# A change to a kernel

A Trainium2 kernel in Tile for eight cores. Each change is traced through the code before it is run; then its result is given, and at the end why.

## The inputs

From the reference program:

~~~python
kernel_name = 'mk_adaln_ffn_d1_seqx_r4_beae27'
~~~

The reference program's inputs, by name, type and shape, before any split over the cores:

~~~text
x: bfloat16 [8, 256, 512]
cond_2048: bfloat16 [8, 512]
L0_cond_W_emb: bfloat16 [512, 1024]
L0_cond_b_emb: bfloat16 [1024]
L0_cond_g_norm: bfloat16 [512]
L0_cond_W_qkv: bfloat16 [512, 1536]
L0_cond_g_q: bfloat16 [32]
L0_cond_g_k: bfloat16 [32]
L0_cond_W_out: bfloat16 [512, 512]
L0_ffn_norm_w: bfloat16 [512]
L0_ffn_gate_w: bfloat16 [32, 512]
L0_ffn_w13: bfloat16 [32, 512, 512]
L0_ffn_w2: bfloat16 [32, 256, 512]
L0_ffn_shared_gate_w: bfloat16 [512, 256]
L0_ffn_shared_up_w: bfloat16 [512, 256]
L0_ffn_shared_down_w: bfloat16 [256, 512]
~~~

## The kernel

This version passes the check below. Parts that the changes do not touch are left out, as marked.

~~~python
from concourse import bass, mybir
from concourse.masks import make_identity
from concourse.kernels.custom_comms.operand import get_peer_info
from concourse.libnrt import PhysicalAddress
from concourse.replica_groups import logical_to_physical_core_id
from concourse.kernels.custom_comms.mesh import tile_mesh_allgather_device
BF = mybir.dt.bfloat16
F32 = mybir.dt.float32
I32 = mybir.dt.int32
AF = mybir.ActivationFunctionType
OP = mybir.AluOpType
AX = mybir.AxisListType
GROUPS = [list(range(8))]
EPS = 1e-6
NE = 32
CAP = 512
NS = 9
BIG = 3.0e38
SAFE = 60.0
def input_shard_spec():
    b = ("core_a", "core_b", "hbm")
    return {"x": (b, None, None), "cond_2048": (b, None)}
def kernel(tc, ins, outs):
    nc = tc.nc
    out = outs[0]
    pid = nc.vector.partition_id()
    pe, act, dve, pool, sp = nc.tensor, nc.scalar, nc.vector, nc.gpsimd, nc.sync
    with tc.sbuf_pool(name="c", bufs=1) as c, tc.sbuf_pool(name="w", bufs=2) as w:
        vecs = c.tile([18, 128], BF, name="vecs")
        x_sb = c.tile([128, 2, 512], BF, name="x_sb")
# ... lines 31 to 37 stand in the diff
            sp.dma_start(out=vecs[16 + i:17 + i, :].rearrange("o (r d) -> o r d", r=4),
                          in_=ins[nm][:].unsqueeze(0).unsqueeze(0).to_broadcast([1, 4, 32]))
        vec2 = c.tile([4, 128], BF, name="vec2")
        pool.dma_start(out=vec2[:], in_=ins["L0_ffn_norm_w"][:].rearrange("(k p) -> k p", p=128))
        gw = c.tile([32, 512], BF, name="gw")
# ... lines 43 to 52 stand in the diff
        wshd = c.tile([128, 2, 512], BF, name="wshd")
        sp.dma_start(out=wshd[:], in_=ins["L0_ffn_shared_down_w"][:, :].rearrange("(k p) f -> p k f", p=128))
        epsc = c.tile([128, 1], F32, name="epsc")
        dve.memset(epsc[:], EPS)
        act.preload_act_table_set("natural_log_exp_and_others")
        ones = c.tile([128, 128], BF, name="ones")
# ... lines 59 to 71 stand in the diff
        iota = c.tile([128, 32], F32, name="iota")
        pool.iota(iota[:], [[1, 32]], base=0, channel_multiplier=0, allow_small_or_imprecise_dtypes=True)
        iotap = c.tile([128, 1], BF, name="iotap")
        pool.iota(iotap[:], [[0, 1]], base=0, channel_multiplier=1, allow_small_or_imprecise_dtypes=True)
        iotaq = c.tile([128, 1], BF, name="iotaq")
        pool.iota(iotaq[:], [[0, 1]], base=-32, channel_multiplier=1, allow_small_or_imprecise_dtypes=True)
        back = c.tile([128, 2], BF, name="back")
        pool.iota(back[:], [[-128, 2]], base=256, channel_multiplier=-1, allow_small_or_imprecise_dtypes=True)
        eo1 = c.tile([128, 4, 33], BF, name="eo1")
        pool.memset(eo1[:], 0.0)
        sus = [c.tile([128, 2, 257], BF, name=f"su{i}") for i in range(3)]
        for su in sus:
            dve.memset(su[:, :, 256:257], 0.0)
        ramp = c.tile([128, 16], F32, name="ramp")
        dve.memset(ramp[:, 0:8], 1.0 / 128)
        dve.memset(ramp[:, 8:16], 0.0)
        before = c.tile([128, 8], BF, name="before")
        dve.tensor_copy(out=before[:], in_=ramp[:, bass.ds(8 - pid, 8)])
        vau = c.tile([128, 2, 16, 33], BF, name="vau")
        dve.memset(vau[:, :, :, 32:33], 1.0)
        lg = c.tile([128, 2, 36], F32, name="lg")
        dve.memset(lg[:, :, 32:36], BIG)
        S = c.tile([128, 2, 32], BF, name="S")
# ... lines 95 to 102 stand in the diff
        cols = c.tile([128, 22], F32, name="cols")
        with tc.psum_pool(name="pa", bufs=2) as pa:
            def tq(shape=(128, 2, 256), dt=F32):
                return pa.tile(list(shape), dt, tag="pq", name="pq")
            def sm(shape, dt=F32):
                return pa.tile(list(shape), dt, tag="sm", name="sm")
            warm = pa.tile([128, 512], F32, tag="po", name="warm", bufs=1)
            wr = w.tile([128, 512], BF, name="wr", bufs=1)
            dve.memset(wr[:], 0.0)
            for i in range(9):
                pe.matmul(warm[:], ones[:], wr[:], start=True, stop=True)
            pv = sm((128, 18), BF)
            pe.transpose(pv[:], vecs[:], ident[0:18, 0:18])
# ... lines 116 to 126 stand in the diff
                scr = w.tile([128, 512], BF, name="scr")
# ... lines 128 to 134 stand in the diff
            pxts = []
            for k in range(4):
                if k % 2 == 0:
                    pxt = pa.tile([128, 2, 256], BF, tag="sc", name="pxt", bufs=3)
                    pxts.append(pxt)
                for t in range(2):
                    pe.transpose(pxt[:, k % 2, 128 * t:128 * t + 128], xn[:, t, 128 * k:128 * k + 128], ident[:])
            pss = sm((128, 8))
            for m in (4, 5, 6, 7, 0, 1, 2, 3):
                for k in range(4):
# ... lines 145 to 151 stand in the diff
            dve.scalar_tensor_tensor(out=gs[:], in0=ss[:, 0:4], scalar=1.0, in1=cols[:, 12:16], op0=OP.add, op1=OP.mult)
            xnT = c.tile([128, 4, 256], BF, name="xnT")
            for k in (0, 2, 1, 3):
                src = pxts[k // 2][:, k % 2, :]
                if k >= 2:
                    act.activation(out=xnT[:, k, :], in_=src, func=AF.Identity, scale=gs[:, k:k + 1], bias=ss[:, 4 + k:5 + k])
# ... lines 158 to 244 stand in the diff
            dve.tensor_mul(out=gn[:], in0=pg[:], in1=cols[:, 18:22].unsqueeze(2).to_broadcast([128, 4, 32]))
            gh = c.tile([128, 4, 2, 32], BF, name="gh")
# ... lines 247 to 275 stand in the diff
            dve.tensor_single_scalar(out=unsafe[:], in_=pun[:], scalar=0.0, op=OP.is_gt)
            flag = nc.values_load(unsafe[0:1, 0:1], min_val=0, max_val=1)
            with tc.If(flag > 0):
                mx = c.tile([128, 2, 16], F32, name="mx")
                for h in range(16):
                    hh = slice(32 * (h % 4), 32 * (h % 4) + 32)
                    pm = tq()
                    for t in range(2):
                        pe.matmul(pm[:, t, :], qkn[hh, h // 4, 0, 128 * t:128 * t + 128], qkn[hh, h // 4, 1, :],
                                  start=True, stop=True)
                    dve.reduce_max(out=mx[:, :, h:h + 1], in_=pm[:], axis=AX.X)
                mxr = c.tile([128, 2, 4, 32], BF, name="mxr")
                dve.memset(mxr[:], 0.0)
                for r in range(4):
                    dve.tensor_scalar_mul(out=mxr[:, :, r, 0:16], in0=mx[:], scalar1=-1.0)
                pmt = sm((128, 256), BF)
                for t in range(2):
                    pe.transpose(pmt[:, 128 * t:128 * t + 128], mxr[:, t, :, :].rearrange("p r h -> p (r h)"), ident[:])
# ... lines 294 to 300 stand in the diff
                return ps.tile(list(shape), dt, tag="mm", name="mm")
            psr = mm((128, 2, 32))
            for t in range(2):
                for k in range(4):
                    for z in range(2):
                        pe.matmul(psr[:, t, :], oT[:, k, 128 * t:128 * t + 128], mr[:, k, z, :],
                                  start=(k == 0 and z == 0), stop=(k == 3 and z == 1))
            pops = [mm((128, 2, 256)) for _ in range(2)]
            sq2 = c.tile([128, 4, 256], BF, name="sq2")
            def outproj(j):
                dst = pops[j // 2][:, j % 2, :]
                for k in range(4):
                    pe.matmul(dst, wout[:, k, 128 * j:128 * j + 128], oT[:, k, :], start=(k == 0), stop=False)
                pe.matmul(dst, ident[:], oT[:, j, :], start=False, stop=True)
# ... lines 315 to 321 stand in the diff
            for t in range(2):
                dve.max(out=m8[:, t, :], in_=lg[:, t, :])
            for t in range(2):
                dve.match_replace(out=lr[:, t, :], in_to_replace=m8[:, t, :], in_values=lg[:, t, :], imm_value=-BIG)
            mask = c.tile([128, 2, 32], BF, name="mask")
            dve.tensor_single_scalar(out=mask[:], in_=lr[:, :, 0:32], scalar=-BIG, op=OP.is_equal)
# ... lines 328 to 333 stand in the diff
            actv = c.tile([32, 1], BF, name="actv")
            dve.tensor_single_scalar(out=actv[:], in_=pcb[0:32, 32:33], scalar=0.0, op=OP.is_gt)
            actf = c.tile([32, 1], F32, name="actf")
            dve.tensor_copy(out=actf[:], in_=actv[:])
            cnt = c.tile([128, 32], BF, name="cnt")
            dve.tensor_copy(out=cnt[:], in_=pcb[:, 0:32])
            call = c.tile([128, 8, 32], BF, name="call")
            tile_mesh_allgather_device(tc, call[:], cnt[:], "R p f -> S p R f", replica_groups=GROUPS)
            act.activation(out=sq2[:, 2:4, :], in_=pops[1][:], func=AF.Square)
            pe.matmul(pcb[0:32, 34:35], tri[0:32, 0:32], actv[:], start=True, stop=True)
            dve.tensor_scalar(out=S[0:32, 0, :], in0=iota[0:32, :], scalar1=pcb[0:32, 34:35], scalar2=actf[:],
                              op0=OP.is_equal, op1=OP.mult)
            pe.matmul(pcb[0:1, 36:68], iotap[0:32, :], S[0:32, 0, :], start=True, stop=True)
            pe.matmul(pcb[0:1, 68:69], actv[:], ones[0:32, 0:1], start=True, stop=True)
            pe.matmul(pcb[0:1, 72:104], iotaq[0:32, :], S[0:32, 0, :], start=True, stop=True)
            eid = c.tile([1, 33], I32, name="eid")
            dve.tensor_copy(out=eid[:], in_=pcb[0:1, 36:69])
            eidw = c.tile([1, 32], I32, name="eidw")
            dve.tensor_scalar(out=eidw[:], in0=pcb[0:1, 72:104], scalar1=32.0, scalar2=None, op0=OP.add)
            ld = c.tile([128, 2, 32], F32, name="ld")
            dve.tensor_tensor(out=ld[:], in0=lg[:, :, 0:32], in1=m8[:, :, 4:5].to_broadcast([128, 2, 32]), op=OP.subtract)
            def loadw(eng, src, wp, tag, bufs, name):
                shape, nm = ([128, 4, 512], "L0_ffn_w13") if name == "w13" else ([128, 2, 512], "L0_ffn_w2")
                wt_ = wp.tile(shape, BF, name=name, tag=name + tag, bufs=bufs)
                ereg = src if not isinstance(src, bass.AP) else eng.value_load(src, min_val=0, max_val=NE - 1)
                eng.dma_start(out=wt_[:], in_=ins[nm][bass.ds(ereg, 1), :, :].rearrange("o (k p) f -> p (o k) f", p=128))
                return wt_
            w13s, w2s = [], []
            for j in range(NS):
# ... lines 363 to 385 stand in the diff
                    pe.matmul(ys[t][:], oT[:, k, 128 * t:128 * t + 128], wout[:, k, :], start=(k == 0), stop=False, skip_group_check=True)
            xo = c.tile([128, 2, 512], F32, name="xo")
            pool.tensor_add(out=xo[:], in0=x_sb[:], in1=o_tok[:])
            prk = mm((128, 2, 32))
            for t in range(2):
                if t:
                    pe.matmul(prk[:, 1, :], ones[:], mask[:, 0, :], start=True, stop=False)
                pe.matmul(prk[:, t, :], tri[:], mask[:, t, :], start=not t, stop=False)
                for r in range(8):
                    pe.matmul(prk[:, t, :], before[:, r:r + 1].to_broadcast([128, 128]), call[:, r, :], start=False, stop=(r == 7))
            ee = c.tile([128, 2, 32], F32, name="ee")
            for t in range(2):
                act.activation(out=ee[:, t, :], in_=ld[:, t, :], func=AF.Exp, scale=rht[:, t:t + 1])
            dum = c.tile([1, 2], F32, name="dum")
            act.activation(out=dum[:], in_=ee[0:1, :, 0], func=AF.Silu)
            em = c.tile([128, 2, 32], F32, name="em")
            dve.tensor_mul(out=em[:], in0=ee[:], in1=mask[:])
            den = c.tile([128, 2], F32, name="den")
            dve.reduce_sum(out=den[:], in_=em[:], axis=AX.X)
            rden = c.tile([128, 2, 1], F32, name="rden")
            dve.reciprocal(out=rden[:, :, 0], in_=den[:])
            wt = c.tile([128, 2, 32], F32, name="wt")
            dve.tensor_mul(out=wt[:], in0=em[:], in1=rden[:].to_broadcast([128, 2, 32]))
            dve.scalar_tensor_tensor(out=wkd[:, :, 0:32], in0=prk[:], scalar=float(CAP), in1=wt[:], op0=OP.is_lt, op1=OP.mult)
            dve.scalar_tensor_tensor(out=wkd[:, :, 32:64], in0=prk[:], scalar=float(CAP), in1=wt[:], op0=OP.is_ge, op1=OP.mult)
            star = c.tile([128, 2, 32], BF, name="star")
            dve.scalar_tensor_tensor(out=star[:], in0=prk[:], scalar=float(CAP - 1), in1=mask[:], op0=OP.is_equal, op1=OP.mult)
            def gu_mm(w13):
                pgg, pu = mm((128, 2, 256)), mm((128, 2, 256))
                for p, o in ((pgg, 0), (pu, 256)):
                    for i in range(2):
                        for k in range(4):
                            pe.matmul(p[:, i, :], w13[:, k, o + 128 * i:o + 128 * i + 128], hT[:, k, :], start=(k == 0), stop=(k == 3))
                sg = w.tile([128, 2, 256], F32, name="sg")
                act.activation(out=sg[:], in_=pgg[:], func=AF.Silu)
                return pu, sg
            def silu_up(w13, dst):
                pu, sg = gu_mm(w13)
                dve.tensor_mul(out=dst, in0=pu[:], in1=sg[:])
            a_sh = c.tile([128, 2, 256], BF, name="a_sh")
            pu_sh, sg_sh = gu_mm(wsh)
            pw = mm((128, 256), BF)
            for t in range(2):
                pe.transpose(pw[:, 128 * t:128 * t + 128], wkd[:, t, :], ident[:])
            pse = mm((32, 40))
            for t in range(2):
                pe.matmul(pse[:, 0:1], star[:, t, :], back[:, t:t + 1], start=(t == 0), stop=(t == 1))
            sidx = c.tile([32, 1], BF, name="sidx")
            dve.tensor_scalar(out=sidx[:], in0=pse[:, 0:1], scalar1=-1.0, scalar2=256.0, op0=OP.mult, op1=OP.add)
            wT = c.tile([128, 256], BF, name="wT")
            dve.tensor_copy(out=wT[:], in_=pw[:])
            pe.matmul(pse[0:1, 4:36], sidx[:], S[0:32, 0, :], start=True, stop=True)
            sid = c.tile([1, 32], I32, name="sid")
            dve.tensor_copy(out=sid[:], in_=pse[0:1, 4:36])
            dve.tensor_mul(out=a_sh[:], in0=pu_sh[:], in1=sg_sh[:])
            wds = c.tile([32, 256], BF, name="wds")
            dve.tensor_copy(out=wds[:], in_=wT[32:64, :])
            def weigh(n, js, a, asl):
                su = sus[n % 3]
                pwb = mm((128, 256))
                pe.matmul(pwb[:], S[:, 0, js].to_broadcast([128, 128]), wT[:], start=True, stop=True)
                dve.tensor_mul(out=a, in0=su[:, :, 0:256], in1=pwb[:].unsqueeze(1).to_broadcast([128, 2, 256]))
                sreg = pool.value_load(sid[0:1, js], min_val=0, max_val=256)
                pool.tensor_copy(out=asl, in_=su[:, :, bass.ds(sreg, 1)])
            def star_out(js, w2, asl, peo):
                for k in range(4):
                    for i in range(2):
                        pe.matmul(peo[:, k:k + 1], w2[:, i, 128 * k:128 * k + 128], asl[:, i, :], start=(i == 0), stop=(i == 1))
            def star_reg(js):
                return act.value_load(eidw[0:1, js], min_val=0, max_val=32)
            def star_put(ereg, peo):
                act.copy(out=eo1[:, :, bass.ds(ereg, 1)], in_=peo)
            nact = nc.values_load(eid[0:1, 32:33], min_val=0, max_val=NE)
            with tc.If(nact > NS):
                with tc.For_i(NS, nact, 1) as j:
                    w13 = loadw(sp, eid[0:1, bass.ds(j, 1)], w, "x", 2, "w13")
                    w2 = loadw(sp, eid[0:1, bass.ds(j, 1)], w, "x", 2, "w2")
                    a = w.tile([128, 2, 256], BF, name="ax")
                    asl = w.tile([128, 2, 1], BF, name="asl")
                    silu_up(w13, sus[2][:, :, 0:256])
                    weigh(2, bass.ds(j, 1), a[:], asl[:])
                    pex = mm((128, 4))
                    star_out(bass.ds(j, 1), w2, asl, pex)
                    star_put(star_reg(bass.ds(j, 1)), pex[:].unsqueeze(2))
# ... lines 470 to 477 left out
            for j in range(NS):
                if j == NS - 1:
                    peo = mm((128, EARLY, 4))
                    for i in range(EARLY):
                        star_out(slice(i, i + 1), w2s[i], asls[i], peo[:, i, :])
                silu_up(w13s[j], sus[j % 3][:, :, 0:256])
                if j == NS - 1:
                    for i in range(EARLY):
                        star_put(regs[i], peo[:, i, :].unsqueeze(2))
                weigh(j, slice(j, j + 1), acts[j][:], asls[j][:])
                regs.append(star_reg(slice(j, j + 1)))
            pairs = [(a_sh, wshd)] + [(acts[j], w2s[j]) for j in range(NS)]
            def down(q, lo, hi, c0=0, c1=256, stop=False):
                t, h = q // 2, slice(256 * (q % 2) + c0, 256 * (q % 2) + c1)
# ... lines 492 to 496 left out
            peo = mm((128, NS - EARLY, 4))
            for j in range(EARLY, NS):
                if j == NS - 1:
                    down(0, 0, 4)
                star_out(slice(j, j + 1), w2s[j], asls[j], peo[:, j - EARLY, :])
            for j in range(EARLY, NS):
                star_put(regs[j], peo[:, j - EARLY, :].unsqueeze(2))
# ... lines 504 to 510 left out
            peb = mm((32, 512), BF)
            for k in range(4):
                pe.transpose(peb[:, 128 * k:128 * k + 128], eoT[:, k, 0:32], ident[:])
# ... lines 514 to 519 left out
            yalls = [c.tile([128, 8, b - a], BF, name=f"yall{n}") for n, (t, a, b) in enumerate(pieces)]
            ybs = [c.tile([128, b - a], BF, name=f"yb{n}") for n, (t, a, b) in enumerate(pieces)]
            fix(0, slice(0, 256), True)
            fix(0, slice(256, 512), True)
            fix(1, slice(0, 512), False)
            for n, (t, a, b) in enumerate(pieces):
# ... lines 526 to 530 left out
            with tc.collective(replica_groups=GROUPS, shared_outs=[y[:] for y in yalls], sems=len(pieces)) as cc:
                for arm in tc.SwitchCoreId([mybir.EngineType.Pool, mybir.EngineType.SP]):
# ... lines 533 to 538 left out
                    for q, (t, a, b) in enumerate(pieces):
                        dst = out[:, 128 * t:128 * t + 128, a:b].rearrange("r p f -> p r f")
                        if rank == 0:
                            sp.dma_start(out=dst[:, 0, :], in_=ybs[q][:])
                            cc.wait_inc(cc.sems[q], sum(bin(m).count("1") for m in masks[1:]), acquire=[yalls[q][:]])
                            sp.dma_start(out=dst[:, 1:8, :], in_=yalls[q][:, 1:8, :])
# ... lines 545 to 547 left out
~~~

## The check

Each version is built for the chip and then run in the instruction-level simulator with its race detector on. The run must end, and the outputs must be finite and agree with the reference within bounds. A version can fail by a data race, a semaphore race, a deadlock, NaN or inf, wrong values, a read of memory that it has not written, or a refusal by the build. The simulator fills memory that was never written with NaN and refuses most reads of bytes that still belong to an earlier tile. Tile gives a tile its slot at its first write; tiles of one tag take their slots in the order in which the code first writes them, while other ready work may be reordered; a deadlock over slots is found when the kernel is built.

## Change 1, to the kernel above

~~~diff
--- before.py
+++ after.py
@@ -31,7 +31,8 @@
         sp.dma_start(out=x_sb[:], in_=ins["x"][0].rearrange("(c p) f -> p c f", p=128))
         act.dma_start(out=vecs[0:4, :], in_=ins["cond_2048"][0, :].rearrange("(k p) -> k p", p=128))
         wemb = c.tile([128, 4, 1024], BF, name="wemb")
-        sp.dma_start(out=wemb[:], in_=ins["L0_cond_W_emb"][:, :].rearrange("(k p) f -> p k f", p=128))
+        for o in (512, 0):
+            sp.dma_start(out=wemb[:, :, o:o + 512], in_=ins["L0_cond_W_emb"][:, o:o + 512].rearrange("(k p) f -> p k f", p=128))
         act.dma_start(out=vecs[4:12, :], in_=ins["L0_cond_b_emb"][:].rearrange("(k p) -> k p", p=128))
         act.dma_start(out=vecs[12:16, :], in_=ins["L0_cond_g_norm"][:].rearrange("(k p) -> k p", p=128))
         for i, nm in ((0, "L0_cond_g_q"), (1, "L0_cond_g_k")):
@@ -43,10 +44,11 @@
         pool.dma_start(out=gw[:], in_=ins["L0_ffn_gate_w"][:, :])
         wqkv = c.tile([128, 4, 3, 512], BF, name="wqkv")
         wq_src = ins["L0_cond_W_qkv"][:, :].rearrange("(k p) f -> p k f", p=128)
-        for i in range(3):
+        for i in range(2):
             sp.dma_start(out=wqkv[:, :, i, :], in_=wq_src[:, :, 512 * i:512 * i + 512])
         wout = c.tile([128, 4, 512], BF, name="wout")
         sp.dma_start(out=wout[:], in_=ins["L0_cond_W_out"][:, :].rearrange("(k p) f -> p k f", p=128))
+        sp.dma_start(out=wqkv[:, :, 2, :], in_=wq_src[:, :, 1024:1536])
         wsh = c.tile([128, 4, 512], BF, name="wsh")
         sp.dma_start(out=wsh[:, :, 0:256], in_=ins["L0_ffn_shared_gate_w"][:, :].rearrange("(k p) f -> p k f", p=128))
         sp.dma_start(out=wsh[:, :, 256:512], in_=ins["L0_ffn_shared_up_w"][:, :].rearrange("(k p) f -> p k f", p=128))
@@ -59,13 +61,13 @@
         dve.memset(ones[:], 1.0)
         ident = c.tile([128, 128], BF, name="ident")
         make_identity(nc, ident[:])
-        selw = c.tile([128, 144], BF, name="selw")
+        selw = c.tile([128, 28], BF, name="selw")
         dve.memset(selw[:], 0.0)
         for r in range(4):
-            dve.memset(selw[32 * r:32 * r + 32, 16 + r:17 + r], 1.0)
-        def sel(i, j):
-            o = 16 - 8 * i - 4 * j
-            return selw[:, o:o + 128]
+            dve.memset(selw[32 * r:32 * r + 32, 12 + r:13 + r], 1.0)
+        def sel(j, t):
+            o = 12 - 8 * j - 4 * t
+            return selw[:, o:o + 16]
         tri = c.tile([128, 128], BF, name="tri")
         pool.affine_select(out=tri[:], in_=ones[:], pattern=[[1, 128]], compare_op=OP.is_gt, fill=0.0,
                            base=0, channel_multiplier=-1)
@@ -95,8 +97,8 @@
         dve.memset(S[:], 0.0)
         wkd = c.tile([128, 2, 128], BF, name="wkd")
         dve.memset(wkd[:], 0.0)
-        def rsqrt(dst, src, tmp, scale):
-            act.activation(out=tmp, in_=src, func=AF.Ln, bias=epsc[:], scale=scale)
+        def rsqrt(dst, src, n, tmp):
+            act.activation(out=tmp, in_=src, func=AF.Ln, bias=epsc[0:src.shape[0], :], scale=1.0 / n)
             act.activation(out=dst, in_=tmp, func=AF.Exp, scale=-0.5)
         o_tok = c.tile([128, 2, 512], BF, name="o_tok")
         oT = c.tile([128, 4, 256], BF, name="oT")
@@ -116,11 +118,13 @@
             dve.tensor_copy(out=cols[:, 0:18], in_=pv[:])
             condT = c.tile([128, 4], BF, name="condT")
             dve.tensor_copy(out=condT[:], in_=pv[:, 0:4])
-            psb = sm((128, 2, 2, 128), BF)
-            selb = c.tile([128, 2, 2, 128], BF, name="selb")
-            for i in range(2):
-                for j in range(2):
-                    pe.transpose(psb[:, i, j, :], sel(i, j), ident[:])
+            gqk = c.tile([128, 1], F32, name="gqk")
+            dve.scalar_tensor_tensor(out=gqk[:], in0=cols[:, 16:17], scalar=1.0, in1=cols[:, 17:18], op0=OP.mult, op1=OP.mult)
+            psb = sm((16, 2, 2, 128), BF)
+            selb = c.tile([16, 2, 2, 128], BF, name="selb")
+            for j in range(2):
+                for t in range(2):
+                    pe.transpose(psb[:, j, t, :], sel(j, t), ident[:])
             dve.tensor_copy(out=selb[:], in_=psb[:])
             ssq = c.tile([128, 2], F32, name="ssq")
             for t in range(2):
@@ -128,7 +132,7 @@
                 act.activation(out=scr[:], in_=x_sb[:, t, :], func=AF.Square, accum_out=ssq[:, t:t + 1])
             rx = c.tile([128, 2], F32, name="rx")
             lx = c.tile([128, 2], F32, name="lx")
-            rsqrt(rx[:], ssq[:], lx[:], 1.0 / 512)
+            rsqrt(rx[:], ssq[:], 512, lx[:])
             xn = c.tile([128, 2, 512], BF, name="xn")
             for t in range(2):
                 dve.tensor_scalar_mul(out=xn[:, t, :], in0=x_sb[:, t, :], scalar1=rx[:, t:t + 1])
@@ -145,7 +149,7 @@
                     pe.matmul(pss[:, m:m + 1], wemb[:, k, 128 * m:128 * m + 128], condT[:, k:k + 1],
                               start=(k == 0), stop=(k == 3))
             for i in range(6):
-                pe.matmul(warm[:], ones[:], selb[:].rearrange("p i j q -> p (i j q)"), start=True, stop=True)
+                pe.matmul(warm[:], ones[:], xn[:, 0, :], start=True, stop=True)
             ss = c.tile([128, 8], F32, name="ss")
             dve.tensor_add(out=ss[:], in0=pss[:], in1=cols[:, 4:12])
             gs = c.tile([128, 4], F32, name="gs")
@@ -158,87 +162,10 @@
                 else:
                     dve.tensor_scalar(out=xnT[:, k, :], in0=src, scalar1=gs[:, k:k + 1], scalar2=ss[:, 4 + k:5 + k],
                                       op0=OP.mult, op1=OP.add)
-            qkn = c.tile([128, 4, 2, 256], BF, name="qkn")
-            def qk(ms):
-                raws, pr = [], sm((128, 256))
-                for i, m in enumerate(ms):
-                    pq = tq()
-                    for j in range(2):
-                        for k in (0, 2, 1, 3):
-                            pe.matmul(pq[:, j, :], wqkv[:, k, j, 128 * m:128 * m + 128], xnT[:, k, :],
-                                      start=(k == 0), stop=(k == 3))
-                    sq = w.tile([128, 2, 256], BF, name="sq")
-                    raw = w.tile([128, 2, 256], BF, name="raw")
-                    dve.tensor_copy(out=raw[:], in_=pq[:])
-                    act.activation(out=sq[:], in_=pq[:], func=AF.Square)
-                    for j in range(2):
-                        pe.matmul(pr[:], sel(i, j), sq[:, j, :], start=(i == 0 and j == 0), stop=(i == len(ms) - 1 and j == 1))
-                    raws.append(raw)
-                lq = w.tile([128, 256], F32, name="lq")
-                r8 = w.tile([128, 256], BF, name="r8")
-                rsqrt(r8[:], pr[:], lq[:], 1.0 / 32)
-                for i, m in enumerate(ms):
-                    pb = sm((128, 2, 256))
-                    for j in range(2):
-                        pe.matmul(pb[:, j, :], selb[:, i, j, :], r8[:], start=True, stop=True)
-                    for j in range(2):
-                        dve.scalar_tensor_tensor(out=qkn[:, m, j, :], in0=pb[:, j, :], scalar=cols[:, 16 + j:17 + j],
-                                                 in1=raws[i][:, j, :], op0=OP.mult, op1=OP.mult)
-            def vt(t):
-                pvv = pa.tile([128, 512], F32, tag="sc", name="pvv", bufs=3)
-                for k in range(4):
-                    pe.matmul(pvv[:], xnT[:, k, 128 * t:128 * t + 128], wqkv[:, k, 2, :], start=(k == 0), stop=(k == 3))
-                vsrc = pvv[:].rearrange("p (h d) -> p h d", h=16)
-                if t:
-                    act.copy(out=vau[:, t, :, 0:32], in_=vsrc)
-                else:
-                    dve.tensor_copy(out=vau[:, t, :, 0:32], in_=vsrc)
-            def scores(m, guard):
-                es = []
-                for r in range(4):
-                    h = slice(32 * r, 32 * r + 32)
-                    hh = 32 * r + 4 * m + r
-                    psc = pa.tile([128, 2, 256], F32, tag="sc", name="psc", bufs=3)
-                    if guard:
-                        pe.matmul(psc[:], ident[h, hh:hh + 1].to_broadcast([32, 128]),
-                                  negT[h, :].unsqueeze(1).to_broadcast([32, 2, 256]), start=True, stop=False)
-                    for t in range(2):
-                        pe.matmul(psc[:, t, :], qkn[h, m, 1, 128 * t:128 * t + 128], qkn[h, m, 0, :],
-                                  start=not guard, stop=True)
-                    e = w.tile([128, 2, 256], BF, name="e", tag=f"e{r}")
-                    act.activation(out=e[:], in_=psc[:], func=AF.Exp, scale=32.0 ** -0.5)
-                    es.append(e)
-                return es
-            def av(m, es):
-                po = pa.tile([128, 2, 4, 33], F32, tag="po", name="po", bufs=1)
-                for q in range(2):
-                    for r in range(4):
-                        for t in range(2):
-                            pe.matmul(po[:, q, r, :], es[r][:, t, 128 * q:128 * q + 128], vau[:, t, 4 * m + r, :],
-                                      start=(t == 0), stop=(t == 1))
-                rec = w.tile([128, 2, 4, 1], F32, name="rec")
-                dve.reciprocal(out=rec[:], in_=po[:, :, :, 32:33])
-                for q in range(2):
-                    dve.tensor_mul(out=o_tok[:, q, 128 * m:128 * m + 128].rearrange("p (r d) -> p r d", r=4),
-                                   in0=po[:, q, :, 0:32], in1=rec[:, q, :, :].to_broadcast([128, 4, 32]))
-                pt = sm((128, 256), BF)
-                for q in range(2):
-                    pe.transpose(pt[:, 128 * q:128 * q + 128], o_tok[:, q, 128 * m:128 * m + 128], ident[:])
-                dve.tensor_copy(out=oT[:, m, :], in_=pt[:])
-            qk((0, 1))
-            qk((2, 3))
-            es0 = scores(0, False)
-            vt(0)
-            vt(1)
-            es1 = scores(1, False)
-            av(0, es0)
-            es0 = scores(2, False)
-            av(1, es1)
-            es1 = scores(3, False)
-            pv2 = tq((128, 4), BF)
+            pv2 = sm((128, 4), BF)
             pe.transpose(pv2[:], vec2[:], ident[0:4, 0:4])
             dve.tensor_copy(out=cols[:, 18:22], in_=pv2[:])
-            pg = tq((128, 4, 32), BF)
+            pg = sm((128, 4, 32), BF)
             for k in range(4):
                 pe.transpose(pg[:, k, :], gw[:, 128 * k:128 * k + 128], ident[0:32, 0:32])
             gn = c.tile([128, 4, 32], F32, name="gn")
@@ -247,29 +174,150 @@
             dve.tensor_copy(out=gh[:, :, 0, :], in_=gn[:])
             dve.tensor_tensor(out=gh[:, :, 1, :], in0=gn[:], in1=gh[:, :, 0, :], op=OP.subtract)
             woT = c.tile([128, 4, 512], BF, name="woT")
-            for j in range(4):
-                pwt = tq((128, 512), BF)
-                for k in range(4):
-                    pe.transpose(pwt[:, 128 * k:128 * k + 128], wout[:, k, 128 * j:128 * j + 128], ident[:])
-                dve.tensor_copy(out=woT[:, j, :], in_=pwt[:])
-            pM = tq((128, 4, 32))
-            for k in range(4):
-                for j in range(4):
-                    for z in range(2):
-                        pe.matmul(pM[:, k, :], woT[:, j, 128 * k:128 * k + 128], gh[:, j, z, :],
-                                  start=(j == 0 and z == 0), stop=(j == 3 and z == 1))
-            mf = c.tile([128, 4, 32], F32, name="mf")
-            dve.tensor_add(out=mf[:], in0=pM[:], in1=gn[:])
             mr = c.tile([128, 4, 2, 32], BF, name="mr")
-            dve.tensor_copy(out=mr[:, :, 0, :], in_=mf[:])
-            dve.tensor_tensor(out=mr[:, :, 1, :], in0=mf[:], in1=mr[:, :, 0, :], op=OP.subtract)
-            av(2, es0)
-            av(3, es1)
-            gp = c.tile([128, 2], F32, name="gp")
-            dve.tensor_mul(out=gp[:, 0:1], in0=cols[:, 16:17], in1=cols[:, 17:18])
-            dve.tensor_mul(out=gp[:, 1:2], in0=gp[:, 0:1], in1=gp[:, 0:1])
+            def wo_t(jj):
+                pwt = tq((128, 2, 512), BF)
+                for j in range(2):
+                    for k in range(4):
+                        pe.transpose(pwt[:, j, 128 * k:128 * k + 128], wout[:, k, 128 * (2 * jj + j):128 * (2 * jj + j) + 128], ident[:])
+                act.copy(out=woT[:, 2 * jj:2 * jj + 2, :], in_=pwt[:])
+            def router_m():
+                pM = tq((128, 4, 32))
+                for k in range(4):
+                    for j in range(4):
+                        for z in range(2):
+                            pe.matmul(pM[:, k, :], woT[:, j, 128 * k:128 * k + 128], gh[:, j, z, :],
+                                      start=(j == 0 and z == 0), stop=(j == 3 and z == 1))
+                mf = c.tile([128, 4, 32], F32, name="mf")
+                dve.tensor_add(out=mf[:], in0=pM[:], in1=gn[:])
+                dve.tensor_copy(out=mr[:, :, 0, :], in_=mf[:])
+                dve.tensor_tensor(out=mr[:, :, 1, :], in0=mf[:], in1=mr[:, :, 0, :], op=OP.subtract)
+            qkn = c.tile([128, 4, 2, 256], BF, name="qkn")
+            raws = [c.tile([128, 2, 256], BF, name=f"raw{m}") for m in range(4)]
+            sqs = [c.tile([128, 2, 256], BF, name=f"sq{m}") for m in range(4)]
+            def qk(m, j, tag="pq"):
+                pq = pa.tile([128, 256], F32, tag=tag, name="pqh", bufs=3 if tag == "sc" else 2)
+                for k in (0, 2, 1, 3):
+                    pe.matmul(pq[:], wqkv[:, k, j, 128 * m:128 * m + 128], xnT[:, k, :], start=(k == 0), stop=(k == 3))
+                act.activation(out=sqs[m][:, j, :], in_=pq[:], func=AF.Square)
+                return pq
+            def raw(m, j, pq):
+                dve.tensor_copy(out=raws[m][:, j, :], in_=pq[:])
+            def norm(m):
+                ph = sm((16, 128))
+                for j in range(2):
+                    for t in range(2):
+                        pe.matmul(ph[:], sel(j, t), sqs[m][:, j, 128 * t:128 * t + 128], start=(j == 0 and t == 0), stop=(j == 1 and t == 1))
+                lr_ = w.tile([16, 128], F32, name="lr_")
+                rr = w.tile([16, 128], BF, name="rr")
+                rsqrt(rr[:], ph[:], 32, lr_[:])
+                return rr
+            def norm2(m, rr):
+                for j in range(2):
+                    pb = sm((128, 256))
+                    for t in range(2):
+                        pe.matmul(pb[:, 128 * t:128 * t + 128], selb[:, j, t, :], rr[:], start=True, stop=True)
+                    if j == 0:
+                        dve.scalar_tensor_tensor(out=qkn[:, m, 0, :], in0=pb[:], scalar=gqk[:], in1=raws[m][:, 0, :],
+                                                 op0=OP.mult, op1=OP.mult)
+                    else:
+                        dve.tensor_mul(out=qkn[:, m, 1, :], in0=pb[:], in1=raws[m][:, 1, :])
+            def vt(t):
+                pvv = tq((128, 512))
+                for k in range(4):
+                    pe.matmul(pvv[:], xnT[:, k, 128 * t:128 * t + 128], wqkv[:, k, 2, :], start=(k == 0), stop=(k == 3))
+                vsrc = pvv[:].rearrange("p (h d) -> p h d", h=16)
+                if t:
+                    act.copy(out=vau[:, t, :, 0:32], in_=vsrc)
+                else:
+                    dve.tensor_copy(out=vau[:, t, :, 0:32], in_=vsrc)
+            es = {}
+            def score(m, r, guard=False):
+                h = slice(32 * r, 32 * r + 32)
+                hh = 32 * r + 4 * m + r
+                psc = pa.tile([128, 2, 256], F32, tag="sc", name="psc", bufs=3)
+                if guard:
+                    pe.matmul(psc[:], ident[h, hh:hh + 1].to_broadcast([32, 128]),
+                              negT[h, :].unsqueeze(1).to_broadcast([32, 2, 256]), start=True, stop=False)
+                for t in range(2):
+                    pe.matmul(psc[:, t, :], qkn[h, m, 1, 128 * t:128 * t + 128], qkn[h, m, 0, :],
+                              start=not guard, stop=True)
+                e = w.tile([128, 2, 256], BF, name="e", tag=f"e{r}")
+                act.activation(out=e[:], in_=psc[:], func=AF.Exp, scale=32.0 ** -0.5)
+                es[m, r] = e
+            def av(m):
+                po = pa.tile([128, 2, 4, 33], F32, tag="po", name="po", bufs=1)
+                for q in range(2):
+                    for r in range(4):
+                        for t in range(2):
+                            pe.matmul(po[:, q, r, :], es[m, r][:, t, 128 * q:128 * q + 128], vau[:, t, 4 * m + r, :],
+                                      start=(t == 0), stop=(t == 1))
+                rec = w.tile([128, 2, 4, 1], F32, name="rec")
+                dve.reciprocal(out=rec[:], in_=po[:, :, :, 32:33])
+                for q in range(2):
+                    dve.tensor_mul(out=o_tok[:, q, 128 * m:128 * m + 128].rearrange("p (r d) -> p r d", r=4),
+                                   in0=po[:, q, :, 0:32], in1=rec[:, q, :, :].to_broadcast([128, 4, 32]))
+            def av_t(m):
+                pt = sm((128, 256), BF)
+                for q in range(2):
+                    pe.transpose(pt[:, 128 * q:128 * q + 128], o_tok[:, q, 128 * m:128 * m + 128], ident[:])
+                dve.tensor_copy(out=oT[:, m, :], in_=pt[:])
+            with tc.manual_schedule(engines={mybir.EngineType.PE, mybir.EngineType.DVE, mybir.EngineType.Activation}):
+                q0 = qk(0, 0)
+                raw(0, 0, q0)
+                k0 = qk(0, 1)
+                raw(0, 1, k0)
+                q1 = qk(1, 0, "sc")
+                raw(1, 0, q1)
+                r0 = norm(0)
+                k1 = qk(1, 1, "sc")
+                norm2(0, r0)
+                wo_t(0)
+                raw(1, 1, k1)
+                r1 = norm(1)
+                for r in range(3):
+                    score(0, r)
+                norm2(1, r1)
+                wo_t(1)
+                q2 = qk(2, 0)
+                raw(2, 0, q2)
+                score(0, 3)
+                k2 = qk(2, 1)
+                raw(2, 1, k2)
+                score(1, 0)
+                score(1, 1)
+                r2 = norm(2)
+                vt(0)
+                norm2(2, r2)
+                score(1, 2)
+                score(1, 3)
+                vt(1)
+                q3 = qk(3, 0)
+                raw(3, 0, q3)
+                score(2, 0)
+                score(2, 1)
+                k3 = qk(3, 1)
+                raw(3, 1, k3)
+                r3 = norm(3)
+                av(0)
+                score(2, 2)
+                norm2(3, r3)
+                score(2, 3)
+                router_m()
+                av_t(0)
+                av(1)
+                for r in range(3):
+                    score(3, r)
+                av_t(1)
+                av(2)
+                score(3, 3)
+                av_t(2)
+                av(3)
+                av_t(3)
+            gp = c.tile([128, 1], F32, name="gp")
+            dve.tensor_mul(out=gp[:], in0=gqk[:], in1=gqk[:])
             gm = c.tile([128, 1], BF, name="gm")
-            dve.tensor_single_scalar(out=gm[:], in_=gp[:, 1:2], scalar=SAFE * SAFE / 32.0, op=OP.is_gt)
+            dve.tensor_single_scalar(out=gm[:], in_=gp[:], scalar=SAFE * SAFE / 32.0, op=OP.is_gt)
             pun = sm((1, 1))
             pe.matmul(pun[:], gm[:], ones[:, 0:1], start=True, stop=True)
             unsafe = c.tile([1, 1], I32, name="unsafe")
@@ -294,7 +342,10 @@
                 negT = c.tile([128, 256], BF, name="negT")
                 dve.tensor_copy(out=negT[:], in_=pmt[:])
                 for m in range(4):
-                    av(m, scores(m, True))
+                    for r in range(4):
+                        score(m, r, True)
+                    av(m)
+                    av_t(m)
         with tc.psum_pool(name="ps", bufs=6, reuse_waits="tile") as ps, tc.psum_pool(name="py", bufs=1, reuse_waits="tile") as py, \
                 tc.manual_schedule(engines={mybir.EngineType.PE, mybir.EngineType.DVE, mybir.EngineType.Activation}):
             def mm(shape=(128, 512), dt=F32):
@@ -315,7 +366,6 @@
             outproj(0)
             outproj(1)
             act.activation(out=sq2[:, 0:2, :], in_=pops[0][:], func=AF.Square)
-            outproj(2)
             dve.tensor_copy(out=lg[:, :, 0:32], in_=psr[:])
             m8 = c.tile([128, 2, 8], F32, name="m8")
             lr = c.tile([128, 2, 36], F32, name="lr")
@@ -328,6 +378,7 @@
             pcb = mm((128, 112))
             for t in range(2):
                 pe.matmul(pcb[0:32, 32:33], mask[:, t, :], ones[:, 0:1], start=(t == 0), stop=(t == 1))
+            outproj(2)
             for t in range(2):
                 pe.matmul(pcb[:, 0:32], ones[:], mask[:, t, :], start=(t == 0), stop=(t == 1))
             outproj(3)
@@ -363,23 +414,24 @@
                 w13s.append(loadw(sp, eid[0:1, j:j + 1], c, str(j), 1, "w13"))
             for j in range(NS):
                 w2s.append(loadw(sp, eid[0:1, j:j + 1], c, str(j), 1, "w2"))
-            pss2 = mm((128, 256))
-            for k in range(4):
-                pe.matmul(pss2[:], ones[:], sq2[:, k, :], start=(k == 0), stop=(k == 3))
             pst = mm((128, 2))
             for t in range(2):
                 for k in range(4):
                     pe.matmul(pst[:, t:t + 1], sq2[:, k, 128 * t:128 * t + 128], ones[:, 0:1], start=(k == 0), stop=(k == 3))
+            rht = c.tile([128, 2], F32, name="rht")
+            rhtb = c.tile([128, 2], BF, name="rhtb")
+            lht = c.tile([128, 2], F32, name="lht")
+            rsqrt(rhtb[:], pst[:], 512, lht[:])
+            act.activation(out=rht[:], in_=lht[:], func=AF.Exp, scale=-0.5)
+            prh = mm((128, 256))
+            for t in range(2):
+                pe.matmul(prh[:, 128 * t:128 * t + 128], rhtb[:, t:t + 1].to_broadcast([128, 128]), ident[:], start=True, stop=True)
             rhb = c.tile([128, 256], BF, name="rhb")
-            lh = c.tile([128, 256], F32, name="lh")
-            rsqrt(rhb[:], pss2[:], lh[:], 1.0 / 512)
+            act.copy(out=rhb[:], in_=prh[:])
             hT = c.tile([128, 4, 256], BF, name="hT")
             for j in range(4):
                 dve.scalar_tensor_tensor(out=hT[:, j, :], in0=pops[j // 2][:, j % 2, :], scalar=cols[:, 18 + j:19 + j],
                                          in1=rhb[:], op0=OP.mult, op1=OP.mult)
-            rht = c.tile([128, 2], F32, name="rht")
-            lht = c.tile([128, 2], F32, name="lht")
-            rsqrt(rht[:], pst[:], lht[:], 1.0 / 512)
             ys = [py.tile([128, 512], F32, name=f"y{t}") for t in range(2)]
             for t in range(2):
                 for k in range(4):
~~~

### Trace

**1. Hunks in order, no judgement.**
- `wemb` is loaded by two DMAs (columns 512..1023, then 0..511).
- `wqkv` slice 2 is loaded after `wout`.
- `selw` shrinks to 28 columns, and `sel(j, t)` is 16 wide.
- `rsqrt` takes `n` and slices `epsc`.
- `gqk` is new; `psb` and `selb` become 16-partition tiles.
- The warm matmuls read `xn[:, 0, :]`.
- `pv2` and `pg` move to tag "sm", ahead of attention.
- Attention is split into `qk`, `raw`, `norm`, `norm2`, `score`, `av`, `av_t`, `wo_t` and `router_m`, called inside a `tc.manual_schedule` over PE, DVE and Activation. Tags: pq, sm, sc, po, e0..e3, rec, lr_, rr.
- `gp` is one column.
- The guarded branch calls `score`, `av`, `av_t`.
- `outproj(2)` moves later.
- `pss2` goes; `rhtb` and `prh` give `rhb`.

**2. Loads.** Do the split loads cover everything? `wemb` halves at o=512 and o=0 cover 1024 columns. `wqkv` i=0,1 cover 0..1023, and `wq_src[:, :, 1024:1536]` is slice 2. `vt` reads it, and Tile tracks that RAW. Nothing is left unwritten.

**3. Selector geometry.** `o = 12 - 8 * j - 4 * t` gives 12, 8, 4, 0, so the last slice ends at 12+16=28, the width of `selw`. The ones column of row group r is 12+r, which lands in slice column 8j+4t+r. For (0,0) that is r; for (1,1) it is 12+r. Sixteen distinct rows result.

The transpose of [128,16] gives [16,128], matching `psb[:, j, t, :]`. `psb` is 2·2·128·2 = 1024 bytes, which fits one bank.

**4. norm and norm2.** `ph` is [16,128]. The first matmul has start true at (0,0), the last has stop at (1,1). Each of the four adds zero outside its own four rows, so row 8j+4t+r holds the sum of squares for head r, side j, token half t. `epsc[0:16, :]` matches 16 partitions.

In `norm2`, `selb[:, j, t, :]` is [16,128] and `rr` is [16,128]; the output `pb[:, 128t:128t+128]` broadcasts the right row. The two starts write disjoint columns and neither accumulates, so the cleared bits do no harm.

`gqk` puts both gains on the query side. Since k is multiplied only by its rsqrt, the dot product is unchanged. The guard's maximum uses the same `qkn`, so it stays consistent.

**5. PSUM banks of pool pa.** pq 2, sm 2, po 1, sc 3 make 8 banks of 2 KiB, the whole PSUM. `pwt` (128,2,512) BF is 2048 bytes, one bank. `pqh` with tag sc asks bufs=3, matching the others.

First trips on sc: the two `pxt` tiles, then q1 in the third slot, then k1 in the first `pxt` slot once `xnT` k=0,1 are written. Those writes precede the scheduled block. On pq: q0, k0, then `wo_t(0)` in q0's slot; q0's Square and `raw(0, 0, q0)` are both written earlier. No wait points forward here.

**6. The e tiles.** `e = w.tile([128, 2, 256], BF, name="e", tag=f"e{r}")` carries no bufs, so it takes the pool's value from `tc.sbuf_pool(name="w", bufs=2)`. Tag e0 in written order: score(0,0) takes slot 0, score(1,0) takes slot 1, and score(2,0) needs slot 0 again.

Is slot 0 free by then? Its only reader is `av(0)`: `pe.matmul(po[:, q, r, :], es[m, r][:, t, ...]`. The call order is `score(2, 0)`, `score(2, 1)`, `k3 = qk(3, 1)`, `raw(3, 1, k3)`, `r3 = norm(3)`, `av(0)`. The third e0 tile is therefore first written before the first one's reader appears.

The removed code called `av(0, es0)` before `scores(2, False)`, so it never had three live.

**7. Does the forward wait close a cycle?** The block covers PE, DVE and Activation with `manual_schedule`, so each is taken to keep the written order.

- Activation: Exp of score(2,0) writes e0 and waits for all `av(0)` matmuls that read es[0,0] on PE. Behind it on Activation stands Exp of score(2,1), then `act.activation(out=sqs[m][:, j, :], in_=pq[:], func=AF.Square)` for m=3, j=1.
- PE: score(2,0), score(2,1), the four matmuls of `qk(3, 1)`, then `norm(3)`, whose matmuls with j=1 read `sqs[3][:, 1, ...]`. `av(0)` follows.

PE at `norm(3)` needs the Square. The Square is behind Exp(2,0). Exp(2,0) needs `av(0)`. `av(0)` is behind `norm(3)` on PE. The cycle is closed. The same holds with e1 for score(2,1).

**8. Could anything open the cycle?** Were PE free to pull `av(0)` forward, it could run: es[0,*], `vau` from vt(0) and vt(1), and po are all available, as po's warm tile is finished. The manual order forbids exactly that. Were Activation free to run the Square first, `norm(3)` would proceed; Activation is also in the listed set. The Trainium skill on ScalarE's queue ("PSUM — Partial Sum Buffer") states strict FIFO, so issued in written order the Square cannot pass the Exp. No second writer or different tag name relieves e0.

**9. Later trips.** score(3,0) would need slot 1 from `av(1)`, which is written before it; score(3,3) likewise. Only the m=2, r=0 and r=1 calls precede their release; (2,2) and (2,3) follow `av(0)`.

**10. Remaining places.** In `ps`, psr, two pops, pcb, pst and prh occupy six slots where psr, pops, pcb, pss2 and pst did. `prh` = broadcast `rhtb` against `ident`, both BF, giving rhtb[n] in column n on all partitions: the needed `rhb`. `rht` is written before `ee` reads it. `lht` is written inside `rsqrt` before the second Exp. `outproj(2)` still precedes the Square of `pops[1]`. `wo_t(0)`, `wo_t(1)` fill all of `woT` before `router_m`. Operands are legal: no GpSimd touch of PSUM, one PSUM tensor per DVE op.

**11. Weighing.** Arithmetic and bank use hold. The one fault is the slot cycle on tags e0 and e1 across PE and Activation, present in every schedule that respects the written order, and found when slots are assigned at build. The remaining uncertainty is the exact meaning of the manual schedule. The forecast is a deadlock.

Verdict before the run: it deadlocks (chance of passing: 5 in 100).

### Result

The version deadlocked.

~~~text
concourse.bass_interp.DeadlockException: Deadlock detected!
Tile e_478 (needed by I-479, InstActivation from kernel.py::246) is waiting for a slot of tag 'e0' of pool 'w' (bufs=2); all of that tag's slots are held by e_370, e_422.
If the tiles on a line above must be live at the same time, raise bufs= for their tag or give some of them another tag.
Core 0, ins I-484, InstActivation from kernel.py::246 deadlocked waiting for instruction I-479, InstActivation from kernel.py::246 to start in instruction I-484
Core 0, ins I-490, InstActivation from kernel.py::202 deadlocked waiting for instruction I-484, InstActivation from kernel.py::246 to start in instruction I-490
Core 0, ins I-491, InstTensorCopy from kernel.py::205 deadlocked waiting for instruction I-490, InstActivation from kernel.py::202 to complete in instruction I-491
Core 0, ins I-495, InstMatmult from kernel.py::210 deadlocked waiting for instruction I-490, InstActivation from kernel.py::202 to complete in instruction I-495
Core 0, ins I-496, InstMatmult from kernel.py::210 deadlocked waiting for instruction I-490, InstActivation from kernel.py::202 to complete in instruction I-496
Core 0, ins I-496, InstMatmult from kernel.py::210 deadlocked waiting for instruction I-495, InstMatmult from kernel.py::210 to start in instruction I-496
Core 0, ins I-499, InstActivation from kernel.py::101 deadlocked waiting for instruction I-496, InstMatmult from kernel.py::210 to complete in instruction I-499
Core 0, ins I-499, InstActivation from kernel.py::101 deadlocked waiting for instruction I-490, InstActivation from kernel.py::202 to start in instruction I-499
Core 0, ins I-500, InstActivation from kernel.py::102 deadlocked waiting for instruction I-499, InstActivation from kernel.py::101 to complete in instruction I-500
Core 0, ins I-502, InstMatmult from kernel.py::253 deadlocked waiting for instruction I-496, InstMatm
~~~

## Trying a fix

Steps 6 and 7 found this: `e_370` and `e_422` are score(0,0) and score(1,0), holding both `e0` slots, and `e_478` is score(2,0). I-484 is score(2,1)'s Exp, I-490 the Square of `qk(3, 1)`. Tags `e0` and `e1` need three slots; the written order stays.

~~~diff
--- before.py
+++ after.py
@@ -243,5 +243,5 @@
                     pe.matmul(psc[:, t, :], qkn[h, m, 1, 128 * t:128 * t + 128], qkn[h, m, 0, :],
                               start=not guard, stop=True)
-                e = w.tile([128, 2, 256], BF, name="e", tag=f"e{r}")
+                e = w.tile([128, 2, 256], BF, name="e", tag=f"e{r}", bufs=3 if r < 2 else 2)
                 act.activation(out=e[:], in_=psc[:], func=AF.Exp, scale=32.0 ** -0.5)
                 es[m, r] = e
~~~

With three slots, score(2,0) and score(2,1) wait for nothing later; score(3,0) and score(3,1) reuse slots released by `av(0)`. Tags `e2` and `e3` are written a third time only after `av(0)`. The two added slots cost 2 KiB per partition; the printed tiles sum to roughly 190 of 208 KiB, so they likely fit. The other tags release backward in written order. A hidden numerical or space fault remains the main risk. Chance of passing: 87 in 100.

The patched version passed the check.

The pass confirms that a third slot for `e0` and `e1` suffices, in the simulator only, since the patched version was not run on a chip. The patch cures the fault, adds no order and keeps the change whole, for 2048 more bytes per partition. The forecast's "roughly 190" KiB is not a sum of printed tiles alone: it guesses at left-out lines, among them the tiles behind `acts` and `pieces`. Calling `av(0)` before `score(2, 0)` is another place to mend, untested.

## Why change 1 failed

The deciding rule is that a tile waits until a slot of its tag is free; the message states it. The second half of the fault, that the engines keep the written order, comes from `tc.manual_schedule` and shows in the message's "to start" waits. Before the change `av(0, es0)` stood ahead of `scores(2, False)`, so the pool's `bufs=2` was enough.

On a chip. The build stops while the instructions are being ordered, so no program exists and nothing reaches a chip.

The trace in hindsight. Steps 6 and 7 decided it, and both hold. Step 7 takes the kept order as assumed, and step 11 leaves "the exact meaning of the manual schedule" open; the message settles it with its waits between Activation instructions. The pass of the patched version also bears out, for the simulator, steps 2 to 5 and 10 on loads, selectors, banks and the six `ps` slots. Step 7's same cycle for e1 is likely, but no run tested it alone: the message names only e0, and the patch gave both tags a third slot at once.

To carry over. When calls are reordered inside a `tc.manual_schedule`, count for each tag the tiles first written before the last reader of the oldest one. If they exceed `bufs`, follow what stands behind the waiting instruction on its engine, and what waits for that on the other engines, to see whether the reader is held back by it.
